# Semaphore ordering in the running-maximum and token-scale stage of the ternary feed-forward block

A Trainium2 kernel in raw Bass, reviewed for correctness before it was run.

## The reference

~~~python
import numpy as np
import jax
import jax.numpy as jnp
def _softmax(x, axis=-1):
    return jax.nn.softmax(x, axis=axis)
def _gelu(x):
    return jax.nn.gelu(x, approximate=True)
def _silu(x):
    return jax.nn.silu(x)
def _sigmoid(x):
    return jax.nn.sigmoid(x)
def _layernorm(x, axis=-1, eps=1e-05):
    m = jnp.mean(x, axis=axis, keepdims=True)
    v = jnp.var(x, axis=axis, keepdims=True)
    return (x - m) / jnp.sqrt(v + eps)
def _scatter_add(tgt, idx, src, axis=0):
    return tgt.at[idx].add(src)
def _segment_sum(src, seg, n):
    return jax.ops.segment_sum(src, seg, n)
kernel_name = 'mk_xattn_ffn_d2_seqx_r2_778531'
def setup_inputs(seed: int=0):
    np.random.seed(seed)
    _w = jnp.asarray
    def _rec_inputs():
        import jax
        import jax.numpy as jnp
        _rk = jax.random.key(seed)
        x = -0.0003929 + 0.9999 * jax.random.normal(jax.random.fold_in(_rk, 1), (8, 512, 512), jnp.float32)
        _lenS = 512 - jax.random.randint(jax.random.fold_in(_rk, 7), (8,), 0, max(1, 512 // 4) + 1, jnp.int32)
        _lenS2 = 512 - jax.random.randint(jax.random.fold_in(_rk, 8), (8,), 0, max(1, 512 // 4) + 1, jnp.int32)
        _ctx_768P = jax.random.normal(jax.random.fold_in(_rk, 11), (8, 16, 384), jnp.float32)
        _ctx_768c = jax.random.dirichlet(jax.random.fold_in(_rk, 511), 0.3 * jnp.ones((16,), jnp.float32), (8, 512))
        _ctx_768t = jnp.einsum('bsk,bkd->bsd', _ctx_768c, _ctx_768P)
        _ctx_768t = _ctx_768t * jax.lax.rsqrt(jnp.mean(jnp.square(_ctx_768t)) + 1e-12) * 0.953939
        ctx_768 = -7.36909e-05 + 0.999899 * (_ctx_768t + 0.3 * jax.random.normal(jax.random.fold_in(_rk, 611), (8, 512, 384), jnp.float32))
        return (x, ctx_768)
    x, ctx_768 = _rec_inputs()
    def _L0_xattn_setup():
        import jax, jax.numpy as jnp
        import numpy as np
        EPS = 1e-08
        key = jax.random.key(seed)
        kv, kt, k1, k2, k3, k4 = jax.random.split(key, 6)
        B, S = (16, 512)
        VD, TD, H = (512, 384, 256)
        visual_features = jax.random.normal(kv, (B, S, VD), dtype=jnp.float32)
        text_features = jax.random.normal(kt, (B, S, TD), dtype=jnp.float32)
        Wv = jax.random.normal(k1, (H, VD), dtype=jnp.float32) * (1.0 / np.sqrt(VD))
        bv = jax.random.normal(k2, (H,), dtype=jnp.float32) * 0.01
        Wt = jax.random.normal(k3, (H, TD), dtype=jnp.float32) * (1.0 / np.sqrt(TD))
        bt = jax.random.normal(k4, (H,), dtype=jnp.float32) * 0.01
        return {'visual_features': visual_features, 'text_features': text_features, 'Wv': Wv, 'bv': bv, 'Wt': Wt, 'bt': bt}
    _L0_xattn_all = _L0_xattn_setup()
    _L0_xattn_in = {k: v for k, v in _L0_xattn_all.items() if k in ('Wv', 'bv', 'Wt', 'bt')}
    del _L0_xattn_all
    def _L0_ffn_setup():
        import jax, jax.numpy as jnp
        import numpy as np
        B, S, D_MODEL, D_HIDDEN = (4, 1024, 512, 2048)
        def act_quant(x):
            scale = 127.0 / jnp.clip(jnp.max(jnp.abs(x), axis=-1, keepdims=True), 1e-05)
            return jnp.clip(jnp.round(x * scale), -128, 127) / scale
        def weight_quant(w):
            scale = 1.0 / jnp.clip(jnp.mean(jnp.abs(w)), 1e-05)
            return jnp.clip(jnp.round(w * scale), -1, 1) / scale
        def bit_linear(x, w):
            xq = x + jax.lax.stop_gradient(act_quant(x) - x)
            wq = w + jax.lax.stop_gradient(weight_quant(w) - w)
            return jnp.einsum('bsd,hd->bsh', xq, wq)
        def depthwise_conv1d(x_bcl, w, b):
            y = jax.lax.conv_general_dilated(x_bcl, w, window_strides=(1,), padding=[(1, 1)], dimension_numbers=('NCH', 'OIH', 'NCH'), feature_group_count=x_bcl.shape[1])
            return y + b[None, :, None]
        key = jax.random.key(seed)
        ks = jax.random.split(key, 5)
        lim1 = 1.0 / np.sqrt(D_MODEL)
        lim2 = 1.0 / np.sqrt(D_HIDDEN)
        limc = 1.0 / np.sqrt(3.0)
        return {'x': jax.random.normal(ks[0], (B, S, D_MODEL), dtype=jnp.float32), 'w1': jax.random.uniform(ks[1], (D_HIDDEN, D_MODEL), jnp.float32, -lim1, lim1), 'conv_w': jax.random.uniform(ks[2], (D_HIDDEN, 1, 3), jnp.float32, -limc, limc), 'conv_b': jax.random.uniform(ks[3], (D_HIDDEN,), jnp.float32, -limc, limc), 'w2': jax.random.uniform(ks[4], (D_MODEL, D_HIDDEN), jnp.float32, -lim2, lim2)}
    _L0_ffn_all = _L0_ffn_setup()
    _L0_ffn_in = {k: v for k, v in _L0_ffn_all.items() if k in ('w1', 'conv_w', 'conv_b', 'w2')}
    del _L0_ffn_all
    def _L1_xattn_setup():
        import jax, jax.numpy as jnp
        import numpy as np
        N_HEADS = 16
        DIMS = 512
        D_CTX = 384
        HEAD = DIMS // N_HEADS
        key = jax.random.key(seed)
        ks = jax.random.split(key, 10)
        s_q = 1.0 / np.sqrt(DIMS)
        s_c = 1.0 / np.sqrt(D_CTX)
        return {'x': jax.random.normal(ks[0], (2, 1024, DIMS), jnp.float32), 'context': jax.random.normal(ks[1], (2, 1024, D_CTX), jnp.float32), 'w_q': jax.random.normal(ks[2], (DIMS, DIMS), jnp.float32) * s_q, 'b_q': jax.random.normal(ks[3], (DIMS,), jnp.float32) * 0.01, 'w_k': jax.random.normal(ks[4], (D_CTX, DIMS), jnp.float32) * s_c, 'b_k': jax.random.normal(ks[5], (DIMS,), jnp.float32) * 0.01, 'w_v': jax.random.normal(ks[6], (D_CTX, DIMS), jnp.float32) * s_c, 'b_v': jax.random.normal(ks[7], (DIMS,), jnp.float32) * 0.01, 'w_o': jax.random.normal(ks[8], (DIMS, DIMS), jnp.float32) * s_q, 'b_o': jax.random.normal(ks[9], (DIMS,), jnp.float32) * 0.01}
    _L1_xattn_all = _L1_xattn_setup()
    _L1_xattn_in = {k: v for k, v in _L1_xattn_all.items() if k in ('w_q', 'b_q', 'w_k', 'b_k', 'w_v', 'b_v', 'w_o', 'b_o')}
    del _L1_xattn_all
    def _L1_ffn_setup():
        import jax, jax.numpy as jnp
        import numpy as np
        DIM = 512
        def _reference_tuple_inner(x, W_r, W_k, W_v, mu_r, mu_k):
            B, T, C = x.shape
            x_prev = jnp.concatenate([jnp.zeros((B, 1, C), x.dtype), x[:, :-1, :]], axis=1)
            xr = mu_r * x + (1.0 - mu_r) * x_prev
            xk = mu_k * x + (1.0 - mu_k) * x_prev
            r = jax.nn.sigmoid(jnp.einsum('btc,dc->btd', xr, W_r))
            k = jnp.einsum('btc,dc->btd', xk, W_k)
            k_act = jnp.square(jax.nn.relu(k))
            out = r * jnp.einsum('btc,dc->btd', k_act, W_v)
            new_state = x[:, -1, :]
            return (out, new_state)
        key = jax.random.key(seed)
        ks = jax.random.split(key, 6)
        B, T, C = (8, 1024, DIM)
        x = jax.random.normal(ks[0], (B, T, C), dtype=jnp.float32)
        s = 1.0 / np.sqrt(C)
        W_r = jax.random.uniform(ks[1], (C, C), jnp.float32, -s, s)
        W_k = jax.random.uniform(ks[2], (C, C), jnp.float32, -s, s)
        W_v = jax.random.uniform(ks[3], (C, C), jnp.float32, -s, s)
        mu_r = jax.random.uniform(ks[4], (C,), jnp.float32)
        mu_k = jax.random.uniform(ks[5], (C,), jnp.float32)
        return {'x': x, 'W_r': W_r, 'W_k': W_k, 'W_v': W_v, 'mu_r': mu_r, 'mu_k': mu_k}
    _L1_ffn_all = _L1_ffn_setup()
    _L1_ffn_in = {k: v for k, v in _L1_ffn_all.items() if k in ('W_r', 'W_k', 'W_v', 'mu_r', 'mu_k')}
    del _L1_ffn_all
    return {'x': x, 'ctx_768': ctx_768, 'L0_xattn_Wv': _L0_xattn_in['Wv'], 'L0_xattn_bv': _L0_xattn_in['bv'], 'L0_xattn_Wt': _L0_xattn_in['Wt'], 'L0_xattn_bt': _L0_xattn_in['bt'], 'L0_ffn_w1': _L0_ffn_in['w1'], 'L0_ffn_conv_w': _L0_ffn_in['conv_w'], 'L0_ffn_conv_b': _L0_ffn_in['conv_b'], 'L0_ffn_w2': _L0_ffn_in['w2'], 'L1_xattn_w_q': _L1_xattn_in['w_q'], 'L1_xattn_b_q': _L1_xattn_in['b_q'], 'L1_xattn_w_k': _L1_xattn_in['w_k'], 'L1_xattn_b_k': _L1_xattn_in['b_k'], 'L1_xattn_w_v': _L1_xattn_in['w_v'], 'L1_xattn_b_v': _L1_xattn_in['b_v'], 'L1_xattn_w_o': _L1_xattn_in['w_o'], 'L1_xattn_b_o': _L1_xattn_in['b_o'], 'L1_ffn_W_r': _L1_ffn_in['W_r'], 'L1_ffn_W_k': _L1_ffn_in['W_k'], 'L1_ffn_W_v': _L1_ffn_in['W_v'], 'L1_ffn_mu_r': _L1_ffn_in['mu_r'], 'L1_ffn_mu_k': _L1_ffn_in['mu_k']}
def reference(x, ctx_768, L0_xattn_Wv, L0_xattn_bv, L0_xattn_Wt, L0_xattn_bt, L0_ffn_w1, L0_ffn_conv_w, L0_ffn_conv_b, L0_ffn_w2, L1_xattn_w_q, L1_xattn_b_q, L1_xattn_w_k, L1_xattn_b_k, L1_xattn_w_v, L1_xattn_b_v, L1_xattn_w_o, L1_xattn_b_o, L1_ffn_W_r, L1_ffn_W_k, L1_ffn_W_v, L1_ffn_mu_r, L1_ffn_mu_k):
    import jax
    import jax.numpy as jnp
    def _L0_xattn_ref(visual_features, text_features, Wv, bv, Wt, bt):
        import jax, jax.numpy as jnp
        import numpy as np
        EPS = 1e-08
        v = jnp.einsum('bsd,hd->bsh', visual_features, Wv) + bv
        t = jnp.einsum('bsd,hd->bsh', text_features, Wt) + bt
        dots = jnp.einsum('bih,bjh->bij', v, t)
        vn = jnp.linalg.norm(v, axis=-1)
        tn = jnp.linalg.norm(t, axis=-1)
        denom = jnp.maximum(vn[:, :, None] * tn[:, None, :], EPS)
        return dots / denom
    def _L0_ffn_ref(x, w1, conv_w, conv_b, w2):
        import jax, jax.numpy as jnp
        import numpy as np
        B, S, D_MODEL, D_HIDDEN = (4, 1024, 512, 2048)
        def act_quant(x):
            scale = 127.0 / jnp.clip(jnp.max(jnp.abs(x), axis=-1, keepdims=True), 1e-05)
            return jnp.clip(jnp.round(x * scale), -128, 127) / scale
        def weight_quant(w):
            scale = 1.0 / jnp.clip(jnp.mean(jnp.abs(w)), 1e-05)
            return jnp.clip(jnp.round(w * scale), -1, 1) / scale
        def bit_linear(x, w):
            xq = x + jax.lax.stop_gradient(act_quant(x) - x)
            wq = w + jax.lax.stop_gradient(weight_quant(w) - w)
            return jnp.einsum('bsd,hd->bsh', xq, wq)
        def depthwise_conv1d(x_bcl, w, b):
            y = jax.lax.conv_general_dilated(x_bcl, w, window_strides=(1,), padding=[(1, 1)], dimension_numbers=('NCH', 'OIH', 'NCH'), feature_group_count=x_bcl.shape[1])
            return y + b[None, :, None]
        h = bit_linear(x, w1)
        h = depthwise_conv1d(h.transpose(0, 2, 1), conv_w, conv_b)
        h = h.transpose(0, 2, 1)
        h = jax.nn.silu(h)
        return bit_linear(h, w2)
    def _L1_xattn_ref(x, context, w_q, b_q, w_k, b_k, w_v, b_v, w_o, b_o):
        import jax, jax.numpy as jnp
        import numpy as np
        N_HEADS = 16
        DIMS = 512
        D_CTX = 384
        HEAD = DIMS // N_HEADS
        B, Lq, D = x.shape
        q = x @ w_q + b_q
        k = context @ w_k + b_k
        v = context @ w_v + b_v
        q = q.reshape(B, Lq, N_HEADS, HEAD)
        k = k.reshape(B, -1, N_HEADS, HEAD)
        v = v.reshape(B, -1, N_HEADS, HEAD)
        scale = 1.0 / np.sqrt(HEAD).astype(np.float32)
        scores = jnp.einsum('bqhd,bkhd->bhqk', q, k) * scale
        weights = jax.nn.softmax(scores, axis=-1)
        out = jnp.einsum('bhqk,bkhd->bqhd', weights, v).reshape(B, Lq, D)
        return out @ w_o + b_o
    def _L1_ffn_ref(x, W_r, W_k, W_v, mu_r, mu_k):
        import jax, jax.numpy as jnp
        import numpy as np
        DIM = 512
        def _reference_tuple_inner(x, W_r, W_k, W_v, mu_r, mu_k):
            B, T, C = x.shape
            x_prev = jnp.concatenate([jnp.zeros((B, 1, C), x.dtype), x[:, :-1, :]], axis=1)
            xr = mu_r * x + (1.0 - mu_r) * x_prev
            xk = mu_k * x + (1.0 - mu_k) * x_prev
            r = jax.nn.sigmoid(jnp.einsum('btc,dc->btd', xr, W_r))
            k = jnp.einsum('btc,dc->btd', xk, W_k)
            k_act = jnp.square(jax.nn.relu(k))
            out = r * jnp.einsum('btc,dc->btd', k_act, W_v)
            new_state = x[:, -1, :]
            return (out, new_state)
        return _reference_tuple_inner(x, W_r, W_k, W_v, mu_r, mu_k)[0]
    x = x + _L0_xattn_ref(_layernorm(x, axis=-1), ctx_768, L0_xattn_Wv, L0_xattn_bv, L0_xattn_Wt, L0_xattn_bt)
    x = x + _L0_ffn_ref(_layernorm(x, axis=-1), L0_ffn_w1, L0_ffn_conv_w, L0_ffn_conv_b, L0_ffn_w2)
    x = x + _L1_xattn_ref(_layernorm(x, axis=-1), ctx_768, L1_xattn_w_q, L1_xattn_b_q, L1_xattn_w_k, L1_xattn_b_k, L1_xattn_w_v, L1_xattn_b_v, L1_xattn_w_o, L1_xattn_b_o)
    x = x + _L1_ffn_ref(_layernorm(x, axis=-1), L1_ffn_W_r, L1_ffn_W_k, L1_ffn_W_v, L1_ffn_mu_r, L1_ffn_mu_k)
    return x
_drawn_inputs = setup_inputs
def setup_inputs(seed=0):
    import zlib
    import numpy as np
    out = dict(_drawn_inputs(seed))
    spreads = {}
    factors = {'L0_xattn_bv': 64.0,
     'L0_xattn_bt': 64.0,
     'L1_xattn_b_q': 33.988,
     'L1_xattn_b_k': 64.0,
     'L1_xattn_b_v': 6.813,
     'L1_xattn_b_o': 6.581,
     'L1_ffn_W_r': 3.172,
     'L1_ffn_mu_r': 7.729}
    for name, (base, spread) in spreads.items():
        noise = np.random.default_rng([zlib.crc32(name.encode()), seed]).standard_normal(out[name].shape)
        drawn = base * np.exp(spread * noise) if base else spread * noise
        out[name] = jnp.asarray(drawn.astype(out[name].dtype))
    for name, factor in factors.items():
        out[name] = (out[name] * factor).astype(out[name].dtype)
    return out
~~~

## The kernel before

This version failed with a data race:

~~~text
RaceCondition: Single-core race (core 0)
WRITE(f_part) without proper synchronization with prior op READ(f_part) which is DVE instruction #349, but this WRITE is only synchronized with DVE instructions through #348.
Prior Instruction I-3108 : DVE TensorTensor wait:S[f_pk]>=3 out=[dt.float32@f_top_set:[[512, 128], [1, 512]]] in=[dt.float32@f_top_set:[[512, 128], [1, 512]], dt.float32@f_part_set:[[512, 128], [1, 512]]] op=AluOpType.max  update:S[f_pk]++1
Current Instruction I-3113 : DVE TensorReduce wait:S[f_g]>=13 out=[dt.float32@f_part_set:[[512, 128], [1, 512]]] in=[dt.float32@w1raw_set+4096:[[8192, 128], [2, 512], [1024, 2], [1, 2]]] op=AluOpType.max axis=AxisListType.XY apply_absolute_value=True  update:S[f_pk]++1
~~~

Parts that the change does not touch are left out, as marked.

~~~python
from contextlib import ExitStack
import numpy as np
import concourse.bass as bass
from concourse import mybir
F32 = mybir.dt.float32
F16 = mybir.dt.float16
BF16 = mybir.dt.bfloat16
ALU = mybir.AluOpType
ACT = mybir.ActivationFunctionType
AX = mybir.AxisListType
P = 128
B, S, D = 8, 512, 512
DC, H0, F = 384, 256, 2048
NH, DH = 16, 32
TT = S // P
KD, KC, KH, KF = D // P, DC // P, H0 // P, F // P
NG = 4
EPS_LN = 1e-5
EPS_DEN = 1e-8
ROUND = 1.5 * 2.0 ** 23
WS = 64.0
MROW = 3 * DH
MS = 64.0
class Tally:
    def __init__(self, sem, per, by=1, credited=None):
        self.sem, self.per, self.by = sem, per, by
        if credited is not None:
            credited.append(self)
    def count(self, b, k):
        return b * (self.per * self.by) + k * self.by + 1
    def wait(self, eng, b, k):
        n = self.count(b, k)
# ... lines 33 to 37 left out
def program(nc, x_d, ctx_d, wv_d, bv_d, wt_d, bt_d, w1_d, cw_d, cb_d, w2_d,
            wq_d, bq_d, wk_d, bk_d, wvv_d, bvv_d, wo_d, bo_d, wr_d, wkk_d, wvo_d, mur_d, muk_d, out_d):
    with ExitStack() as ctx:
        X = ctx.enter_context(nc.sbuf_tensor("X", [P, B * TT * D], F32))
        ident = ctx.enter_context(nc.sbuf_tensor("ident", [P, P], F32))
        ones = ctx.enter_context(nc.sbuf_tensor("ones", [P, P], F32))
        mhalf = ctx.enter_context(nc.sbuf_tensor("mhalf", [P, TT], F32))
        banks = [ctx.enter_context(nc.psum_tensor(f"bank{i}", [P, 512], F32)) for i in range(8)]
        def tile(b, q):
            return X[:, bass.ds(b * (TT * D) + q * D, D)]
        wsum = ctx.enter_context(nc.sbuf_tensor("wsum", [P, 2 * B], F32))
        env = dict(nc=nc, wsum=wsum, X=X, ident=ident, ones=ones, mhalf=mhalf, banks=banks, tile=tile)
        with ExitStack() as ffn:
            raw = [ffn.enter_context(nc.sbuf_tensor(n, [P, KD * F], F32)) for n in ("w1raw", "w2raw")]
# ... lines 52 to 61 left out
def norm_tools(env, a, sem, tally, load=None, parts=False):
    nc, X, tile = env["nc"], env["X"], env["tile"]
    st, mv, ve, rstd, z = a["st"], a["mv"], a["ve"], a["rstd"], a["z"]
    s_st, s_mv, s_ve, s_rstd, s_z, s_T = (tally(n, per) for n, per in
                                          (("st", TT), ("mv", TT), ("ve", 1), ("rstd", 1), ("z", TT), ("T", KD)))
    def stats(e, b, q):
# ... lines 68 to 122 left out
def cosine_attention(env, x_d, ctx_d, wv_d, bv_d, wt_d, bt_d, raw, w1_d, w2_d):
    nc, X, tile, banks, ident, ones = (env[k] for k in ("nc", "X", "tile", "banks", "ident", "ones"))
    with ExitStack() as ctx:
        sb = lambda n, shape, dt=F32: ctx.enter_context(nc.sbuf_tensor("a_" + n, shape, dt))
        sem = lambda n: ctx.enter_context(nc.semaphore("a_" + n))
# ... lines 128 to 139 left out
        T, PB, NT, NV, DB = banks[0:2], banks[2:4], banks[4], banks[5], banks[6:8] + banks[2:4]
        credited = []
        tally = lambda n, per, by=1: Tally(sem(n), per, by, credited)
        s_x, s_cf = tally("x", 1, 16), tally("cf", 1, 16)
        s_hi, s_lo, s_bias, s_const, s_ws = (sem(n) for n in ("hi", "lo", "bias", "const", "ws"))
# ... lines 145 to 322 left out
        def _(e):
            e.wait_ge(s_const, 4)
            def project(b):
                s_y.wait(e, b, 0)
                for i, m in enumerate(order):
# ... lines 328 to 332 left out
                    s_pf.wait(e, b, max(i - 1, 0))
                    k, wh, wl, ih, il = (KD, wvh, wvl, zh, zl) if v else (KC, wth, wtl, ch, cl)
                    for c in range(k):
                        cols = slice(c * H0 + (m % KH) * P, c * H0 + (m % KH + 1) * P)
# ... lines 337 to 382 left out
def ternary_ffn(env, raw, w1_d, cw_d, cb_d, w2_d):
    nc, X, tile, banks, ident, ones = (env[k] for k in ("nc", "X", "tile", "banks", "ident", "ones"))
    with ExitStack() as ctx:
        sb = lambda n, shape, dt=F32: ctx.enter_context(nc.sbuf_tensor("f_" + n, shape, dt))
        sem = lambda n: ctx.enter_context(nc.semaphore("f_" + n))
        credited = []
        tally = lambda n, per, by=1: Tally(sem(n), per, by, credited)
        a = dict(st=sb("st", [P, TT, 6]), mv=sb("mv", [P, TT, 2]), ve=sb("ve", [P, TT]), rstd=sb("rstd", [P, TT]),
                 z=sb("z", [P, TT, D]))
# ... lines 392 to 394 left out
        NG, NQ = 8, 8
# ... lines 396 to 408 left out
        NY, NTP, GJ = 3, 3, 4
        ORDER = tuple(range(NG, KF)) + tuple(range(NG))
        SCALED = (7, 8, 8, 9, 10, 10, 11, 12, 13, 14, 15, 15, 16, 17, 18, 19)
        SECOND = (15, 16, 16, 17, 18, 18, 19, 20, 20, 21, 21, 22, 23, 23, 24, 25)
        BY_ACT = (1, 2, 4, 5, 7, 8, 10, 11, 12, 13, 14)
        SHIFT = 1536.0
        RAISE = ROUND + 0x6600
        TAIL_SHARED = (2, 4, 7, 9, 12, 14)
# ... lines 417 to 420 left out
        HB, AB, OB = banks[0:3], banks[3], banks[4:8]
        NHB = len(HB)
# ... lines 423 to 425 left out
        s_h, s_y, s_c1, s_g = (tally(n, KF) for n in ("h", "y", "c1", "g"))
        s_t, s_c3, s_pk = tally("t", KF), tally("c3", KF), tally("pk", 2 * KF // GJ - 1)
        s_aT, s_am2, s_dg, s_rs2, s_bc, s_s2b = (tally(n, k) for n, k in
                                                 (("aT", 1), ("am2", 3), ("dg", TT), ("rs2", 1), ("bc", 1), ("s2b", 1)))
# ... lines 430 to 434 left out
        def g(odd, j):
            return (others if odd and j < NG else pairs)[:, j // 2, :, j % 2]
        on_act = lambda r: r in BY_ACT
        nact = lambda r: sum(i < r for i in BY_ACT)
        hb = lambda odd, j: HB[(j + odd) % NHB][:, :]
        first_bank = lambda c: banks[3 - c % 2]
        zbank = lambda c: OB[c - 1] if c else AB
        in_step = lambda when, j: [r for r in range(KF) if when(r) == j]
        dve_step = lambda r: SCALED[r] + 1
        act_step = lambda r: SCALED[r] + 2
        def rounded(e, b, r):
            if on_act(r):
                s_ga.wait(e, b, nact(r + 1))
            else:
                s_gq.wait(e, b, r + 1 - nact(r + 1))
        def slot(e, b, r):
            if r < NQ:
                s_l2.wait(e, b - 1, r + NQ + 1 if r + NQ + 1 < KF else s_l2.per)
            else:
                s_l2.wait(e, b, r - NQ + 1)
        def steps(e, step):
            step(0, 0, False, False, True, True)
            step(1, 1, True, False, True, True)
            with e.Fori(1, B // 2 - 1) as pair:
                step(pair * 2, 0, True, True, True, True)
                step(pair * 2 + 1, 1, True, True, True, True)
            step(B - 2, 0, True, True, True, False)
            step(B - 1, 1, True, True, False, False)
        credit(nc, credited)
        block = ctx.enter_context(nc.Block())
        @block.sync
        def _(e):
            e.dma_start(cw[:, :], cw_d).then_inc(s_wd, 16)
            e.dma_start(cb[:, :], cb_d).then_inc(s_wd, 16)
            e.wait_ge(s_wd, 32)
        @block.gpsimd
        def _(e):
            e.memset(nround[:, :], -ROUND).then_inc(s_c, 1)
            e.memset(round_c[:, :], ROUND).then_inc(s_c, 1)
            e.memset(shift[:, :], RAISE).then_inc(s_c, 1)
            e.memset(nshift[:, :], -SHIFT).then_inc(s_c, 1)
            def scaled(b, odd, r):
                if r == 0:
                    s_s2b.wait(e, b, 1)
                o = g(odd, ORDER[r])
                e.tensor_tensor(o, o, s2b[:, :], ALU.mult).then_inc(s_u.sem, 1)
            def tap(b, j):
                s_t.wait(e, b, j + 1)
                s_c1.wait(e, b, j + 1)
                o = y[:, j % NY, 0:S - 1]
                e.tensor_tensor(o, o, t[:, j % NTP, 0:S - 1], ALU.add).then_inc(s_c3.sem, 1)
            def step(b, odd, has_a, has_c, ahead, ahead2):
                for j in range(KF):
                    if has_c:
                        for r in in_step(lambda r: SCALED[r] - KF, j):
                            scaled(b - 2, odd, r)
                    if has_a:
                        for r in in_step(lambda r: SCALED[r], j):
                            scaled(b - 1, 1 - odd, r)
                    if ahead2 and j == 14:
                        ln_p(e, b + 2)
                    tap(b, j)
            ln_p(e, 0)
            ln_p(e, 1)
            steps(e, step)
            for r in (12, 13, 14, 15):
                scaled(B - 2, 0, r)
            s_s2b.wait(e, B - 1, 1)
            for r in TAIL_SHARED:
                o = g(1, ORDER[r])
                e.tensor_tensor(o, o, s2b[:, :], ALU.mult).then_inc(s_u.sem, 1)
        @block.scalar
        def _(e):
            def high(b, odd, c, bank):
                s_h.wait(e, b - 1, 0)
                s_T.wait(e, b, c + 1)
                e.activation(zh(odd, c), bank[:, :], ACT.Copy).then_inc(s_zh.sem, 1)
            def middle(b, odd, j):
                s_g.wait(e, b, j - NY + 1)
                s_h.wait(e, b, j + 1)
                e.activation(y[:, j % NY, :], hb(odd, j), ACT.Identity, bias=cb[:, j:j + 1],
                             scale=cwm[:, 3 * j + 1:3 * j + 2]).then_inc(s_y.sem, 1)
            def late(b, odd, j):
                s_c3.wait(e, b, j + 1 - NTP)
                e.activation(t[:, j % NTP, 0:S - 1], hb(odd, j)[:, 1:S], ACT.Copy,
                             scale=cwm[:, 3 * j + 2:3 * j + 3]).then_inc(s_t.sem, 1)
            def silu(b, odd, j, reused):
                s_c3.wait(e, b, j + 1)
                if reused:
                    if j < NG:
                        rounded(e, b - 2, NG + j)
                    else:
                        rounded(e, b - 1, j - NG)
                e.activation(g(odd, j), y[:, j % NY, :], ACT.Silu).then_inc(s_g.sem, 1)
            def whole(b, odd, r):
                slot(e, b, r)
                s_u.wait(e, b, r + 1)
                e.activation(gq[:, r % NQ, :], g(odd, ORDER[r]), ACT.Identity, bias=shift[:, 0:1]).then_inc(s_ga.sem, 1)
            def rescaled(b, q):
                s_am.wait(e, b, 3)
                e.activation(z[:, q, :], z[:, q, :], ACT.Identity, scale=s1[:, q:q + 1], bias=round_c[:, 0:1])\
                    .then_inc(s_r1.sem, 1)
            def spread_out(b):
                s_u.wait(e, b, 0)
                s_bc.wait(e, b, 1)
                e.activation(s2b[:, :], AB[:, :], ACT.Copy).then_inc(s_s2b.sem, 1)
            def step(b, odd, has_a, has_c, ahead, ahead2):
                for j in range(KF):
                    mine = []
                    if has_c:
                        mine += [(b - 2, odd, r) for r in in_step(lambda r: act_step(r) - KF, j) if on_act(r)]
                    if has_a:
                        mine += [(b - 1, 1 - odd, r) for r in in_step(act_step, j) if on_act(r)]
                    middle(b, odd, j)
                    late(b, odd, j)
                    for m in mine:
                        whole(*m)
                    if j >= 2:
                        silu(b, odd, j - 2, has_c if j - 2 < NG else has_a)
                    elif has_a:
                        silu(b - 1, 1 - odd, KF - 2 + j, has_c)
                    if has_a and j == 7:
                        spread_out(b - 1)
                    if not has_a and j == 6:
                        e.wait_ge(s_ws, 2)
                        e.activation(w2sum[:, :], AB[:, :], ACT.Copy).then_inc(s_wq, 1)
                    if ahead and j in (4, 5):
                        rescaled(b + 1, 2 * (j - 4))
                        rescaled(b + 1, 2 * (j - 4) + 1)
                    if ahead:
                        for c in in_step(lambda c: (10, 11, 11, 12)[c] if c < KD else -1, j):
                            high(b + 1, 1 - odd, c, zbank(c))
            e.wait_ge(s_c, 4)
            e.activation(ident16[:, :], ident[:, :], ACT.Copy).then_inc(s_c, 1)
            for q in range(TT):
                rescaled(0, q)
            for c in range(KD):
                high(0, 0, c, first_bank(c))
            for n, (r, q) in enumerate(((w1raw, w1q), (w2raw, w2q))):
                for i in range(KD):
                    e.wait_ge(s_wt, 2 * (KD * n + i + 1))
                    last = e.activation(q[:, i * F:(i + 1) * F], r[:, i * F:(i + 1) * F], ACT.Identity,
                                        bias=nround[:, 0:1])
                last.then_inc(s_wq, 1)
            e.wait_ge(s_wm, 4)
            e.wait_ge(s_wq, 2)
            steps(e, step)
            silu(B - 1, 1, KF - 2, True)
            silu(B - 1, 1, KF - 1, True)
            for r in (10, 11, 12, 13, 14):
                whole(B - 2, 0, r)
            spread_out(B - 1)
            for n, r in enumerate(TAIL_SHARED):
                o = g(1, ORDER[r])
                e.wait_ge(s_u.sem, s_u.count(B - 1, n + 1))
                slot(e, B - 1, r)
                e.activation(gq[:, r % NQ, :], o, ACT.Identity, bias=shift[:, 0:1]).then_inc(s_ga.sem, 1)
        @block.vector
        def _(e):
            def weights():
                e.tensor_reduce(wsum[:, :], env["wsum"][:, :].rearrange("p (b i) -> p i b", i=2), AX.X, ALU.add)\
                    .then_inc(s_ws, 1)
                e.wait_ge(s_wp, 1)
                e.tensor_scalar(wm[:, :], HB[0][:, 0:2], 1.0 / (F * D), 1e-5, ALU.mult, ALU.max).then_inc(s_wm, 1)
                e.wait_ge(s_wm, 1)
                e.reciprocal(wr[:, :], wm[:, :]).then_inc(s_wm, 1)
                e.wait_ge(s_wm, 2)
                e.wait_ge(s_wd, 32)
                e.tensor_scalar(cwm[:, :], cw[:, :], wm[:, 0:1], None, ALU.mult).then_inc(s_wm, 2)
                for n, r in enumerate((w1raw, w2raw)):
                    for i in range(KD):
                        part = r[:, i * F:(i + 1) * F]
                        e.tensor_scalar(part, part, wr[:, n:n + 1], 1.0, ALU.mult, ALU.min).then_inc(s_wt, 1)
                        e.wait_ge(s_wt, 2 * (KD * n + i) + 1)
                        e.tensor_scalar(part, part, -1.0, ROUND, ALU.max, ALU.add).then_inc(s_wt, 1)
            def token_scales(b):
                s_z.wait(e, b, TT)
                e.tensor_reduce(am[:, :], z[:, :, :], AX.X, ALU.max, apply_absolute_value=True).then_inc(s_am.sem, 1)
                s_am.wait(e, b, 1)
                e.tensor_scalar(rs1[:, :], am[:, :], 1e-5, 1.0 / 127.0, ALU.max, ALU.mult).then_inc(s_am.sem, 1)
                s_am.wait(e, b, 2)
                e.reciprocal(s1[:, :], rs1[:, :]).then_inc(s_am.sem, 1)
            def rescale(b, q):
                s_r1.wait(e, b, q + 1)
                e.tensor_scalar(z[:, q, :], z[:, q, :], ROUND, rs1[:, q:q + 1], ALU.subtract, ALU.mult)\
                    .then_inc(s_r2.sem, 1)
            def low(b, odd, c, bank):
                s_zh.wait(e, b, c + 1)
                e.tensor_tensor(zl(odd, c), bank[:, :], zh(odd, c), ALU.subtract).then_inc(s_zl.sem, 1)
            def whole(b, odd, r):
                slot(e, b, r)
                s_u.wait(e, b, r + 1)
                e.tensor_scalar(gq[:, r % NQ, :], g(odd, ORDER[r]), RAISE, None, ALU.add).then_inc(s_gq.sem, 1)
            def taps(b, odd, j):
                s_y.wait(e, b, j + 1)
                s_t.wait(e, b, j + 1)
                h, o = hb(odd, j), y[:, j % NY, :]
                e.scalar_tensor_tensor(o[:, 1:S], h[:, 0:S - 1], cwm[:, 3 * j:3 * j + 1], o[:, 1:S],
                                       ALU.mult, ALU.add).then_inc(s_c1.sem, 1)
            def largest(b, odd, k):
                s_g.wait(e, b, GJ * (k + 1))
                if k == 0:
                    s_aT.wait(e, b, 0)
                    s_pk.wait(e, b, 0)
                elif k == 1:
                    s_bc.wait(e, b, 0)
                src = others if odd and k < NG // GJ else pairs
                e.tensor_reduce(flat if k else top[:, :],
                                src[:, GJ // 2 * k:GJ // 2 * (k + 1), :, :].rearrange("p j s i -> p s j i"),
                                AX.XY, ALU.max, apply_absolute_value=True).then_inc(s_pk.sem, 1)
                if k:
                    s_pk.wait(e, b, 2 * k)
                    e.tensor_tensor(top[:, :], top[:, :], flat, ALU.max).then_inc(s_pk.sem, 1)
            def scales(b):
                s_aT.wait(e, b, 1)
                e.tensor_reduce(am2[:, :], AB[:, :].rearrange("p (q n) -> p q n", n=P), AX.X, ALU.max)\
                    .then_inc(s_am2.sem, 1)
                s_am2.wait(e, b, 1)
                e.tensor_scalar(q2[:, :], am2[:, :], 1e-5, 1.0 / 127.0, ALU.max, ALU.mult).then_inc(s_am2.sem, 1)
                s_am2.wait(e, b, 2)
                e.reciprocal(s2[:, :], q2[:, :]).then_inc(s_am2.sem, 1)
                s_am2.wait(e, b, 3)
                s_bc.wait(e, b, 0)
                for q in range(TT):
                    e.tensor_scalar(diag[:, q, :], ident[:, :], s2[:, q:q + 1], None, ALU.mult)\
                        .then_inc(s_dg.sem, 1)
            def residual(b, odd, q):
                s_rs2.wait(e, b, 1)
                s_l2.wait(e, b, KF + q)
                e.scalar_tensor_tensor(tile(b, q), OB[q][:, :], rs2[:, odd, q:q + 1], tile(b, q),
                                       ALU.mult, ALU.add).then_inc(s_res.sem, 1)
            def back(b, odd):
                s_am2.wait(e, b, 2)
                s_res.wait(e, b - 1, 0)
                e.tensor_scalar(rs2[:, odd, :], q2[:, :], wm[:, 1:2], None, ALU.mult)\
                    .then_inc(s_rs2.sem, 1)
            def step(b, odd, has_a, has_c, ahead, ahead2):
                for j in range(KF):
                    taps(b, odd, j)
                    if has_c:
                        for r in in_step(lambda r: dve_step(r) - KF, j):
                            if not on_act(r):
                                whole(b - 2, odd, r)
                    if has_a:
                        for r in in_step(dve_step, j):
                            if not on_act(r):
                                whole(b - 1, 1 - odd, r)
                    if ahead and j == 0:
                        token_scales(b + 1)
                    if has_a and j == 1:
                        largest(b - 1, 1 - odd, 3)
                    if has_a and j == 3:
                        scales(b - 1)
                        back(b - 1, 1 - odd)
                    if ahead and j in (4, 5):
                        rescale(b + 1, 2 * (j - 4))
                        rescale(b + 1, 2 * (j - 4) + 1)
                    if j in (6, 13, 14):
                        largest(b, odd, (6, 13, 14).index(j))
                    if has_c and j in (8, 9):
                        residual(b - 2, odd, 2 * (j - 8))
                        residual(b - 2, odd, 2 * (j - 8) + 1)
                    if ahead:
                        for c in in_step(lambda c: (11, 11, 12, 12)[c] if c < KD else -1, j):
                            low(b + 1, 1 - odd, c, zbank(c))
                    if ahead2:
                        for q in in_step(lambda q: (7, 7, 10, 11)[q] if q < TT else -1, j):
                            stats(e, b + 2, q)
                        if j == 12:
                            moments(e, b + 2)
                        if j == 15:
                            normalise(e, b + 2)
            for q in range(TT):
                stats(e, 0, q)
            moments(e, 0)
            normalise(e, 0)
            token_scales(0)
            for q in range(TT):
                rescale(0, q)
            weights()
            for c in range(KD):
                low(0, 0, c, first_bank(c))
            for q in range(TT):
                stats(e, 1, q)
            moments(e, 1)
            normalise(e, 1)
            e.wait_ge(s_wm, 4)
            e.wait_ge(s_wq, 2)
            steps(e, step)
            largest(B - 1, 1, 3)
            whole(B - 2, 0, 15)
            scales(B - 1)
            back(B - 1, 1)
            for q in range(TT):
                residual(B - 2, 0, q)
            e.wait_ge(s_s2b.sem, s_s2b.count(B - 1, 1))
            mine = [r for r in range(KF) if r not in TAIL_SHARED]
            for n, r in enumerate(mine):
                o = g(1, ORDER[r])
                e.tensor_tensor(o, o, s2b[:, :], ALU.mult).then_inc(s_tm, 1)
                if n:
                    e.wait_ge(s_tm, n)
                    slot(e, B - 1, mine[n - 1])
                    e.tensor_scalar(gq[:, mine[n - 1] % NQ, :], g(1, ORDER[mine[n - 1]]), RAISE, None,
                                    ALU.add).then_inc(s_gq.sem, 1)
            e.wait_ge(s_tm, len(mine))
            slot(e, B - 1, mine[-1])
            e.tensor_scalar(gq[:, mine[-1] % NQ, :], g(1, ORDER[mine[-1]]), RAISE, None,
                            ALU.add).then_inc(s_gq.sem, 1)
            for q in range(TT):
                residual(B - 1, 1, q)
        @block.tensor
        def _(e):
            def linear1(b, odd, j):
                if j == 0:
                    s_zl.wait(e, b, KD)
                s_c1.wait(e, b, j + 1 - NHB if odd or j >= NHB else min(j - 1, 0))
                for c in range(KD):
                    cols = slice(c * F + j * P, c * F + (j + 1) * P)
                    e.matmul(hb(odd, j), w1q[:, cols], zh(odd, c), start=(c == 0), stop=False)
                    last = e.matmul(hb(odd, j), w1q[:, cols], zl(odd, c), start=False, stop=(c == KD - 1))
                last.then_inc(s_h.sem, 1)
            def maxima(b):
                s_pk.wait(e, b, s_pk.per)
                for q in range(TT):
                    last = e.transpose(AB[:, q * P:(q + 1) * P], top[:, q * P:(q + 1) * P], ident[:, :])
                last.then_inc(s_aT.sem, 1)
            def spread(b):
                s_dg.wait(e, b, TT)
                e.matmul(AB[:, :], ones[:, :], diag[:, :, :], start=True, stop=True).then_inc(s_bc.sem, 1)
            def unshift():
                for q in range(TT):
                    e.matmul(OB[q][:, :], nshift[:, :], w2sum[:, :], start=True, stop=False)
            def products(r):
                for q in range(TT):
                    last = e.matmul(OB[q][:, :], whole16[:, r % NQ, q * P:(q + 1) * P, 0], w2q[:, ORDER[r] * D:(ORDER[r] + 1) * D],
                                    start=False, stop=(r == KF - 1))
                    if r == KF - 1 or q == TT - 1:
                        last.then_inc(s_l2.sem, 1)
            def linear2(b, r, split=False):
                if r == 0:
                    s_res.wait(e, b, 0)
                    if split:
                        s_zl.wait(e, b + 2, KD)
                    unshift()
                rounded(e, b, r)
                products(r)
            def transposed(b, c, has_c, first):
                if c == 0:
                    s_r2.wait(e, b, TT)
                    if first:
                        e.wait_ge(s_wq, 3)
                    s_s2b.wait(e, b - 1, 0)
                elif has_c:
                    s_res.wait(e, b - 3, c)
                chunk(e, b, c, zbank(c))
            def step(b, odd, has_a, has_c, ahead, ahead2):
                for j in range(KF):
                    linear1(b, odd, j)
                    if has_c:
                        for r in in_step(lambda r: SECOND[r] - KF, j):
                            linear2(b - 2, r)
                    if has_a:
                        for r in in_step(lambda r: SECOND[r], j):
                            linear2(b - 1, r, ahead)
                    if not has_a and j == 3:
                        e.wait_ge(s_wq, 2)
                        for i in range(KF):
                            last = e.matmul(AB[:, :], ident16[:, :], w2q[:, i * D:(i + 1) * D],
                                            start=(i == 0), stop=(i == KF - 1))
                        last.then_inc(s_ws, 1)
                    if has_a and j == 4:
                        maxima(b - 1)
                    if has_a and j == 7:
                        spread(b - 1)
                    if ahead:
                        for c in in_step(lambda c: (10, 11, 12, 12)[c] if c < KD else -1, j):
                            transposed(b + 1, c, has_c, not has_a)
            e.wait_ge(s_ws, 1)
            e.matmul(HB[0][:, 0:2], ones[:, :], wsum[:, :], start=True, stop=True).then_inc(s_wp, 1)
            s_r2.wait(e, 0, TT)
            for c in range(KD):
                s_zl.wait(e, 0, max(c - 1, 0))
                chunk(e, 0, c, first_bank(c))
            e.wait_ge(s_wq, 1)
            steps(e, step)
            for r in range(1, 13):
                linear2(B - 2, r)
            maxima(B - 1)
            for r in range(13, KF):
                linear2(B - 2, r)
            spread(B - 1)
            s_res.wait(e, B - 1, 0)
            unshift()
            for r in range(KF):
                if r in TAIL_SHARED:
                    e.wait_ge(s_ga.sem, s_ga.count(B - 1, TAIL_SHARED.index(r) + 1))
                else:
                    e.wait_ge(s_gq.sem, s_gq.count(B - 1, sum(i not in TAIL_SHARED for i in range(r + 1))))
                products(r)
def softmax_attention(env, ctx_d, wq_d, bq_d, wk_d, bk_d, wv_d, bv_d, wo_d, bo_d):
    nc, X, tile, banks, ident, ones = (env[k] for k in ("nc", "X", "tile", "banks", "ident", "ones"))
    UNITS = 4 * TT
    NSH = 12
    SPARSE_K, SPARSE_V = (-1, 1, 3), (7, 9, 11, 13)
    K_UNITS = (SPARSE_K, (-1, 0, 1), (3, 4, 5), SPARSE_K)
    V_UNITS = (SPARSE_V, (12, 13, 14, 15), SPARSE_V, SPARSE_V)
    T_UNITS, STATS_UNIT = (4, 6, 8, 10), 10
    OUTPUT = {1: ((0, 0),), 2: ((0, 1),), 3: ((0, 2), (0, 3)), 5: ((1, 0),), 6: ((1, 1),), 7: ((1, 2), (1, 3)),
              9: ((2, 0),), 10: ((2, 1),), 11: ((2, 2), (2, 3)), 13: ((3, 0),), 14: ((3, 1),), 15: ((3, 2), (3, 3))}
    RESIDUAL = {4: 0, 8: 1, 12: 2}
    A_UNIT, A_LATE = 11, 1
    RC_UNITS, AN_UNIT = ((3, 5, 7, 8), (4, 6, 8, 10), (3, 5, 7, 8), (3, 5, 7, 8)), (9, 12, 9, 9)
    SLOT = (0, 4, 8, 4)
    MAX_AHEAD = 2
    PV_UNIT, DN_UNIT, DN_LATE = (6, 10, 14), 14, 2
    with ExitStack() as ctx:
        sb = lambda n, shape, dt=F32: ctx.enter_context(nc.sbuf_tensor("s_" + n, shape, dt))
        sem = lambda n: ctx.enter_context(nc.semaphore("s_" + n))
        credited = []
        tally = lambda n, per, by=1: Tally(sem(n), per, by, credited)
        z = sb("z", [P, TT, D])
        a = dict(st=sb("st", [P, TT, 6]), mv=sb("mv", [P, TT, 2]), ve=sb("ve", [P, TT]), rstd=sb("rstd", [P, TT]),
# ... lines 858 to 866 left out
        QA, KA = sb("QA", [P, NG, 4, S], F16), sb("KA", [P, NG, 4, S], F16)
        V = sb("V", [P, NG, TT, 4 * DH])
        mx, mrow = sb("mx", [P, TT, 4]), sb("mrow", [4, S], F16)
        E = sb("E", [P, 12, S])
        AT = sb("AT", [P, 2, S])
# ... lines 872 to 894 left out
        def group(b, m, ahead):
            return (b, m + ahead) if m + ahead < NG else (b + 1, m + ahead - NG)
        def steps(step, e):
            def batch(b, first, last):
# ... lines 899 to 903 left out
        def what(b, m, first, last):
            return (None if last and m + 2 >= NG else group(b, m, 2),
                    None if last and m + 1 >= NG else group(b, m, 1),
                    (b, m - 1) if m else None if first else (b - 1, NG - 1))
        credit(nc, credited)
        block = ctx.enter_context(nc.Block())
# ... lines 910 to 942 left out
        def _(e):
# ... lines 944 to 950 left out
            def low(b, m, w):
                s_sh[(m - 1) % NG][w].wait(e, b, NSH if m else 0)
                s_qkh.wait(e, b, 2 * m + w + 1)
                e.tensor_tensor(qkl[:, w, :], qkf[:, :], qkh[:, w, :], ALU.subtract).then_inc(s_qkl.sem, 1)
# ... lines 955 to 989 left out
        def _(e):
# ... lines 991 to 998 left out
            def queries(b, m, w):
                s_qkl.wait(e, b, 2 * m + w)
                s_p.wait(e, b, 2 * m + w + 1)
                e.activation(qkf[:, :], (R6, R7)[w][:, :], ACT.Identity, bias=(bq, bk)[w][:, m:m + 1],
                             scale=1 / WS).then_inc(s_qkf.sem, 1)
                s_sh[(m - 1) % NG][w].wait(e, b, NSH if m else 0)
                s_qkf.wait(e, b, 2 * m + w + 1)
                e.activation(qkh[:, w, :], qkf[:, :], ACT.Copy).then_inc(s_qkh.sem, 1)
# ... lines 1007 to 1036 left out
            def rows(b, m):
                s_mT.wait(e, b, m + 1)
                s_md[(m - 1) % NG].wait(e, b, 1 if m else 0)
                e.activation(mrow[:, :], MX[0][0:4, :], ACT.Copy, scale=-1.0 / MS).then_inc(s_mrow.sem, 1)
                e.wait_ge(s_mrow.sem, s_mrow.count(b, m + 1))
# ... lines 1042 to 1291 left out
def channel_mix(env, wr_d, wkk_d, wvo_d, mur_d, muk_d, out_d):
    nc, X, tile, banks, ident = (env[k] for k in ("nc", "X", "tile", "banks", "ident"))
    with ExitStack() as ctx:
        sb = lambda n, shape, dt=F32: ctx.enter_context(nc.sbuf_tensor("m_" + n, shape, dt))
        sem = lambda n: ctx.enter_context(nc.semaphore("m_" + n))
        credited = []
        tally = lambda n, per, by=1: Tally(sem(n), per, by, credited)
        a = dict(st=sb("st", [P, TT, 6]), mv=sb("mv", [P, TT, 2]), ve=sb("ve", [P, TT]), rstd=sb("rstd", [P, TT]),
                 z=sb("z", [P, TT, D]))
# ... lines 1301 to 1310 left out
        T, KB, RB, VB = banks[0:2], banks[2:4], banks[4:6], banks[6:8]
# ... lines 1312 to 1500 left out
def kernel(**inputs):
# ... lines 1502 to 1526 left out
    for name, a in laid:
        a = _np.ascontiguousarray(a)
        arrays[f"in_{name}"] = a
        args.append(nc.dram_tensor(f"in_{name}", a.shape, _mybir.dt.from_np(a.dtype), kind="ExternalInput").ap())
    args.append(nc.dram_tensor("out_x", (B, S, D), _mybir.dt.float32, kind="ExternalOutput").ap())
# ... lines 1532 to 1535 left out
~~~

## The change

The ternary feed-forward pipeline takes a running absolute maximum over the hidden activations in four chunks. It uses one scratch tile for the partial maximum of each chunk after the first, then builds diagonal scale matrices from the result. The change makes each later chunk wait until the previous chunk's combine has finished reading the scratch tile. It also makes the scale stage wait for the whole maximum sequence before it writes the diagonals.

~~~diff
--- before.py
+++ after.py
@@ -637,8 +637,10 @@
                     s_aT.wait(e, b, 0)
                     s_pk.wait(e, b, 0)
                 elif k == 1:
                     s_bc.wait(e, b, 0)
+                else:
+                    s_pk.wait(e, b, 2 * k - 1)
                 src = others if odd and k < NG // GJ else pairs
                 e.tensor_reduce(flat if k else top[:, :],
                                 src[:, GJ // 2 * k:GJ // 2 * (k + 1), :, :].rearrange("p j s i -> p s j i"),
                                 AX.XY, ALU.max, apply_absolute_value=True).then_inc(s_pk.sem, 1)
@@ -653,8 +655,9 @@
                 e.tensor_scalar(q2[:, :], am2[:, :], 1e-5, 1.0 / 127.0, ALU.max, ALU.mult).then_inc(s_am2.sem, 1)
                 s_am2.wait(e, b, 2)
                 e.reciprocal(s2[:, :], q2[:, :]).then_inc(s_am2.sem, 1)
                 s_am2.wait(e, b, 3)
+                s_pk.wait(e, b, s_pk.per)
                 s_bc.wait(e, b, 0)
                 for q in range(TT):
                     e.tensor_scalar(diag[:, q, :], ident[:, :], s2[:, q:q + 1], None, ALU.mult)\
                         .then_inc(s_dg.sem, 1)
~~~

## The check

The check is the build for the chip, then a run in the instruction-level simulator with its race detector on. The run must end, and the outputs must be finite and agree with the reference within bounds. The ways it can end:

A. it passes
B. a data race: two accesses to the same memory (SBUF, PSUM or DRAM) that nothing orders, a PSUM bank conflict among them
C. a semaphore race: a wait that different increments can meet, or an increment or clear that is not ordered with a wait and can change what the wait sees
D. deadlock or hang: instructions wait on each other for ever, whether the build finds the cycle, the simulator stops, or the run times out
E. NaN or inf turns up in an output or on the way
F. wrong values: finite, but they differ from the reference by more than the check allows
G. a read of memory that was never written or still holds another tile's data, or an access out of bounds
H. the build refuses the kernel: no space, an operand or instruction that the hardware rules do not allow, or a check of the builder such as low-precision accumulation
I. the chip stops the program with an error

## The review, before the run

**The reported race.** `s_pk` has `per` = 2·16/4 − 1 = 7. `largest` increments it once for k=0 and twice for each of k=1, 2, 3, which is 7 in all. After the combine of chunk k−1 the count is 2k−1, so `s_pk.wait(e, b, 2 * k - 1)` asks for 3 at k=2 and 5 at k=3. For b=0, k=2 that is `f_pk>=4`. The failing trace had reached only `>=3`, so instruction #349 is now covered.

**First use of the scratch tile per batch.** At k=1 the tile is guarded by `s_bc.wait(e, b, 0)`. The previous combine is covered by `s_pk.wait(e, b, 0)` at k=0. Safe.

**The wait in `scales`.** `s_pk.wait(e, b, s_pk.per)` is met by `largest(b-1, ..., 3)` at j=1, and `scales(b-1)` follows at j=3. In the tail, `largest(B - 1, 1, 3)` also comes first. After the initial credit only DVE increments `s_pk`, in order, so there is no deadlock and no ambiguous increment.

**`top`.** It is rewritten after `s_aT.wait(e, b, 0)`, and the combines are ordered by `s_pk.wait(e, b, 2 * k)`. Safe.

**HB banks.** There are three banks for 16 chunks, so the batch boundary does not line up. `(j + odd) % NHB` and the special case `min(j - 1, 0)` handle it. At an even batch, j=0 reuses the bank of odd j=14 and waits for that tap; j=1 reuses that of j=15 and waits for it. Safe.

**`y` and `t` rings.** These have the same geometry, `NY, NTP, GJ = 3, 3, 4`, but every access uses the local index: `y[:, j % NY, :]` in `middle`, `taps`, `tap` and `silu`, and `t[:, j % NTP, ...]`. Nothing carries the offset 16 % 3 = 1 across the batch boundary.

Batch 0, j=15 lives in slot 0, and batch 1, j=0 also takes slot 0. On ACT, step 1 runs `middle(1,0)`, `late(1,0)`, `silu(0,14)`, `middle(1,1)`, `late(1,1)`, `silu(0,15)`. So `middle(1,0)` overwrites slot 0 before `silu(0,15)` reads it.

The waits do not prevent this:
- `s_g.wait(e, b, j - NY + 1)` is count(1, −2) = 16 − 2 + 1 = 15. Less the initial credit, that means silus 0..13 of batch 0.
- `s_h.wait(e, b, j + 1)` means linear1(1,0) is done. That matmul waited on `s_c1` at (1, −2), so only taps 0..13 are known complete.
- DVE `taps(0,15)` and Pool `tap(0,15)` both read and write slot 0 and are ordered with neither.
- From the other side, `taps(0,15)` waits for `s_y` and `s_t` at (0,16), which say nothing about `middle(1,0)`.

DVE also runs `largest` for k=1 and k=2 at j=13 and 14, so it is probably late for tap 15 and ACT can overwrite first.

`t` repeats the fault. `late(1,0)` waits for `s_c3` at (1, −2), so Pool taps 0..13 are done, while Pool `tap(0,15)` still reads slot 0.

The earlier run stopped in batch 0, before this boundary. The allocations of `y` and `t` are left out, but no allocation separates two accesses that use the same index. If no detector stopped it, `silu(0,15)` would also give wrong values.

**Other items.** Shapes, dtypes and layouts do not change, and the earlier version built and ran into this stage. Numerics do not change. The omitted parts of softmax attention and channel mix cannot be checked here, but they run later.

**Least trusted place:** the `y`/`t` slots when ACT goes from chunk 15 of one batch to chunk 0 of the next.

A 6%, B 87%, C 1%, D 2%, E 0.5%, F 2%, G 0.5%, H 0.5%, I 0.5%

Forecast: B

## The result

The version failed with a data race.

~~~text
RaceCondition: Single-core race (core 0)
READ(f_y) without proper synchronization with prior op WRITE(f_y) which is Activation instruction #197, but this READ is only synchronized with Activation instructions through #195.
Prior Instruction I-1738 : ACT Activation wait:S[f_h]>=18 out=[dt.float32@f_y_set:[[1536, 128], [1, 512]]] in=[dt.float32@bank1_set:[[512, 128], [1, 512]], dt.float32@f_cb_set:[[16, 128], [1, 1]], dt.float32@f_cwm_set+1:[[48, 128], [1, 1]], 0] func=ActivationFunctionType.Identity  update:S[f_y]++1
Current Instruction I-3119 : DVE TensorScalarPtr wait:S[f_t]>=17 out=[dt.float32@f_y_set+1:[[1536, 128], [1, 511]]] in=[dt.float32@bank0_set:[[512, 128], [1, 511]], dt.float32@f_cwm_set+45:[[48, 128], [1, 1]], dt.float32@f_y_set+1:[[1536, 128], [1, 511]]] op0=AluOpType.mult reverse0=False op1=AluOpType.add reverse1=False apply_transpose=False is_tensor_scalar_addr=False is_scalar_tensor_tensor=True is_tensor_tensor_scan=False negate_second_output=False  update:S[f_c1]++1
Prior Instruction Traceback:
  File
~~~

## The repair

A later version passed the same check. Against the failing version:

~~~diff
--- before.py
+++ after.py
@@ -400,19 +400,19 @@
         zhs, zls = sb("zh", [P, 2, KD, S], F16), sb("zl", [P, 2, KD, S], F16)
         zh = lambda odd, c: zhs[:, odd, c, :]
         zl = lambda odd, c: zls[:, odd, c, :]
         cw, cwm, cb = sb("cw", [P, 3 * KF]), sb("cwm", [P, 3 * KF]), sb("cb", [P, KF])
         am, s1, rs1 = sb("am", [P, TT]), sb("s1", [P, TT]), sb("rs1", [P, TT])
         am2, q2, s2, rs2 = sb("am2", [P, TT]), sb("q2", [P, TT]), sb("s2", [P, TT]), sb("rs2", [P, 2, TT])
         part, top = sb("part", [P, TT, P]), sb("top", [P, S])
         s2b = sb("s2b", [P, S])
         diag, flat = part, part[:, :, :].rearrange("p q n -> p (q n)")
-        NY, NTP, GJ = 3, 3, 4
+        NY, NTP, GJ = 4, 3, 4
         ORDER = tuple(range(NG, KF)) + tuple(range(NG))
         SCALED = (7, 8, 8, 9, 10, 10, 11, 12, 13, 14, 15, 15, 16, 17, 18, 19)
         SECOND = (15, 16, 16, 17, 18, 18, 19, 20, 20, 21, 21, 22, 23, 23, 24, 25)
         BY_ACT = (1, 2, 4, 5, 7, 8, 10, 11, 12, 13, 14)
         SHIFT = 1536.0
         RAISE = ROUND + 0x6600
         TAIL_SHARED = (2, 4, 7, 9, 12, 14)
         y, t = sb("y", [P, NY, S]), sb("t", [P, NTP, S])
         wsum, wm, wr = sb("wsum", [P, 2]), sb("wm", [P, 2]), sb("wr", [P, 2])
@@ -472,34 +472,34 @@
             e.memset(nround[:, :], -ROUND).then_inc(s_c, 1)
             e.memset(round_c[:, :], ROUND).then_inc(s_c, 1)
             e.memset(shift[:, :], RAISE).then_inc(s_c, 1)
             e.memset(nshift[:, :], -SHIFT).then_inc(s_c, 1)
             def scaled(b, odd, r):
                 if r == 0:
                     s_s2b.wait(e, b, 1)
                 o = g(odd, ORDER[r])
                 e.tensor_tensor(o, o, s2b[:, :], ALU.mult).then_inc(s_u.sem, 1)
-            def tap(b, j):
+            def tap(b, odd, j):
                 s_t.wait(e, b, j + 1)
                 s_c1.wait(e, b, j + 1)
                 o = y[:, j % NY, 0:S - 1]
-                e.tensor_tensor(o, o, t[:, j % NTP, 0:S - 1], ALU.add).then_inc(s_c3.sem, 1)
+                e.tensor_tensor(o, o, t[:, (j + odd) % NTP, 0:S - 1], ALU.add).then_inc(s_c3.sem, 1)
             def step(b, odd, has_a, has_c, ahead, ahead2):
                 for j in range(KF):
                     if has_c:
                         for r in in_step(lambda r: SCALED[r] - KF, j):
                             scaled(b - 2, odd, r)
                     if has_a:
                         for r in in_step(lambda r: SCALED[r], j):
                             scaled(b - 1, 1 - odd, r)
                     if ahead2 and j == 14:
                         ln_p(e, b + 2)
-                    tap(b, j)
+                    tap(b, odd, j)
             ln_p(e, 0)
             ln_p(e, 1)
             steps(e, step)
             for r in (12, 13, 14, 15):
                 scaled(B - 2, 0, r)
             s_s2b.wait(e, B - 1, 1)
             for r in TAIL_SHARED:
                 o = g(1, ORDER[r])
                 e.tensor_tensor(o, o, s2b[:, :], ALU.mult).then_inc(s_u.sem, 1)
@@ -509,20 +509,20 @@
                 s_h.wait(e, b - 1, 0)
                 s_T.wait(e, b, c + 1)
                 e.activation(zh(odd, c), bank[:, :], ACT.Copy).then_inc(s_zh.sem, 1)
             def middle(b, odd, j):
                 s_g.wait(e, b, j - NY + 1)
                 s_h.wait(e, b, j + 1)
                 e.activation(y[:, j % NY, :], hb(odd, j), ACT.Identity, bias=cb[:, j:j + 1],
                              scale=cwm[:, 3 * j + 1:3 * j + 2]).then_inc(s_y.sem, 1)
             def late(b, odd, j):
-                s_c3.wait(e, b, j + 1 - NTP)
-                e.activation(t[:, j % NTP, 0:S - 1], hb(odd, j)[:, 1:S], ACT.Copy,
+                s_c3.wait(e, b, j + 1 - NTP if odd or j >= NTP else min(j - 1, 0))
+                e.activation(t[:, (j + odd) % NTP, 0:S - 1], hb(odd, j)[:, 1:S], ACT.Copy,
                              scale=cwm[:, 3 * j + 2:3 * j + 3]).then_inc(s_t.sem, 1)
             def silu(b, odd, j, reused):
                 s_c3.wait(e, b, j + 1)
                 if reused:
                     if j < NG:
                         rounded(e, b - 2, NG + j)
                     else:
                         rounded(e, b - 1, j - NG)
                 e.activation(g(odd, j), y[:, j % NY, :], ACT.Silu).then_inc(s_g.sem, 1)
~~~

## Which parts matter

Each of these was run through the same check:

- only the part of the repair at lines 409 to 409 (from `NY, NTP, GJ = 3, 3, 4`) of the failing version: failed with a data race ("RaceCondition: Single-core race (core 0) / WRITE(f_t) without proper synchronization with prior op WRITE(f_t) which is Activation instruction #195, but this WRITE is only synchronized with Activation instructions through #193. / Prior Instruction I-1732 : ACT Activation wait:S[f_c3]>=14 out=[dt.float32@f_t_set:[[1536, 128], [1, 511]]] in=[dt.float32@bank0_set+1:[[512, 128], [1, 511]], 0, dt.float32@f_cwm_set+47:[[48, 128], [1, 1]], 0] func=ActivationFunctionType.Copy  update:S[f_t]++1")
- only the part of the repair at lines 518 to 519 (from `s_c3.wait(e, b, j + 1 - NTP)`) of the failing version: failed with a data race, as before
- the repair without its part at lines 409 to 409 (from `NY, NTP, GJ = 3, 3, 4`) of the failing version: failed with a data race, as before
- the repair without its part at lines 485 to 485 (from `e.tensor_tensor(o, o, t[:, j % NTP, 0:S - 1], ALU.add).then_inc(s_c3.s`) of the failing version: failed with a data race ("RaceCondition: Single-core race (core 0) / READ(f_t) without proper synchronization with prior op WRITE(f_t) which is Activation instruction #204, but this READ is only synchronized with Activation instructions through #198. / Prior Instruction I-1753 : ACT Activation wait:S[f_c3]>=17 out=[dt.float32@f_t_set:[[1536, 128], [1, 511]]] in=[dt.float32@bank0_set+1:[[512, 128], [1, 511]], 0, dt.float32@f_cwm_set+8:[[48, 128], [1, 1]], 0] func=ActivationFunctionType.Copy  update:S[f_t]++1")
- the repair without its part at lines 518 to 519 (from `s_c3.wait(e, b, j + 1 - NTP)`) of the failing version: failed with a data race ("RaceCondition: Single-core race (core 0) / WRITE(f_t) without proper synchronization with prior op WRITE(f_t) which is Activation instruction #195, but this WRITE is only synchronized with Activation instructions through #193. / Prior Instruction I-1732 : ACT Activation wait:S[f_c3]>=14 out=[dt.float32@f_t_set:[[1536, 128], [1, 511]]] in=[dt.float32@bank0_set+1:[[512, 128], [1, 511]], 0, dt.float32@f_cwm_set+47:[[48, 128], [1, 1]], 0] func=ActivationFunctionType.Copy  update:S[f_t]++1")

## Why

**What the message names.** `Tally.count` gives 16b + k + 1 for `s_h`, `s_y` and `s_t`. The write waits for `S[f_h]>=18`, which is `s_h.wait(e, b, j + 1)` at b=1, j=0. Bank1 and `cwm_set+1` agree, so it is `middle(1, 1, 0)`. The read waits for `S[f_t]>=17` and uses `cwm_set+45` = 3·15, so it is `taps` for batch 0, chunk 15.

**Why they meet.** The lines are `NY, NTP, GJ = 3, 3, 4` and `y[:, j % NY, :]`. The slot index restarts at each batch, and 16 % 3 = 1. Chunk 15 of one batch and chunk 0 of the next both take slot 0, so the distance of three chunks on which `s_g.wait(e, b, j - NY + 1)` relies shrinks to one.

At (1, 0) that wait asks for count 16 − 2 + 1 = 15, which covers silus 0 to 13. The matmul behind `f_h>=18` waited on `s_c1` at the same count, so it proves taps 0 to 13. Nothing holds `middle` back for chunk 15.

**The instruction numbers.** ACT's code order is middle(0,15), late(0,15), silu(0,13), middle(1,0). A run of parts prints late(0,15) as #195 (`cwm_set+47`, `f_c3>=14`), so middle(1,0) is #197. The tap waits for late(0,15), hence "only synchronized with Activation instructions through #195". In the simulated order the write came first, so chunk 15's row was already overwritten.

**A wait would not cure it.** With three slots and this index, `middle(1, 1, 0)` would have to wait for silu(0,15). ACT's code places silu(0,15) after middle(1,1), so ACT would wait on its own later instruction (not run).

**What the repair does.** With `NY` = 4, 16 % 4 = 0 and the ring closes at the batch boundary. Slot 0 was last used by chunk 12. The same wait line now asks for count 14, which is silus 0 to 12, and silu 12 itself waited for the Pool's tap 12. The collision is gone, so this is a cure.

**`t` has the same fault.** With only the `NY` part, the run failed on `f_t`, with late(0,15) (#195) as the earlier writer. The next user of slot 0 in code order is late(1,0). The repair moves odd batches by one slot and changes the wait to `j + 1 - NTP if odd or j >= NTP else min(j - 1, 0)`, as `linear1` already does for the banks. For an odd batch, j=0 takes slot 1, last used by chunk 13, and waits for Pool taps 0 to 13. For the next even batch, j=0 takes slot 0, last used by chunk 14, and waits through tap 14; j=1 waits for all 16.

**All three places are needed.** Leaving out line 409 gave the failure as before. Leaving out lines 518 to 519 gave the `f_t` write race. Leaving out line 485 gave a read race against late(1,2) (#204, `cwm_set+8`): the reader, synchronized through late(1,0) (#198), still used the unshifted slot. The change of signature and call of `tap` only carries `odd`.

**What has nothing to do with it.** The two added `s_pk` waits do not touch `y` or `t`, and the passing version keeps them. The old index was already there; the earlier run stopped at the `f_part` race, a lower-numbered DVE instruction (I-3113 against I-3119).

**Not settled.** No run shows whether both `s_pk` waits are needed. By the index alone `NTP` = 4 should also close the `t` ring, but whether it fits in SBUF beside `NY` = 4 is not shown, and this was not run.

## On a chip

Yes: the Trainium skill's page "PSUM — Partial Sum Buffer" says ScalarE's queue is strictly first-in first-out, and the code issues `middle(1, 1, 0)` before silu(0,15), so that silu would read slot 0 after the next batch's write. The loss of the DVE and Pool updates would depend on timing. This rests on that page and the code; no chip run is shown.

## The review in hindsight

The forecast was right and named the pair that the tool reported. The deciding step was to divide the trip count by the ring size, "Nothing carries the offset 16 % 3 = 1 across the batch boundary", and then to turn each wait at (1, −2) into a list of finished silus and taps. Comparing with `(j + odd) % NHB`, which does carry the offset, made the gap visible.

It also found the twin fault in `t`, which a run of parts confirmed, and correctly cleared the new `s_pk` waits. One consequence of its silu remark was not drawn: ACT's code order alone makes silu(0,15) read the overwritten slot, so a wait on `middle` could not repair it.

## What to carry to other kernels

When a ring is indexed by a counter that restarts each outer trip, check that the ring size divides the trip count; otherwise the reuse distance of some slots shrinks at the boundary and waits written for the full distance prove too little. Work out the last trip against the next first trip with real counts, for every ring indexed that way. When a slot index is shifted, change the writer, the reader and the release wait together. After one race is repaired, examine the later code afresh, because each run shown here reports a single race.
